# A change to a kernel

A Trainium2 kernel in raw Bass. Each change is traced through the code before it is run; then its result is given, and at the end why.

## The inputs

The reference program's inputs, by name, type and shape:

~~~text
L0_attn_x: float32 [2, 1024, 256]
L0_attn_norm_w: float32 [256]
L0_attn_norm_b: float32 [256]
L0_attn_x_proj_w: float32 [256, 256]
L0_attn_dt_proj_w: float32 [256, 128]
L0_attn_dt_proj_b: float32 [256]
L0_attn_A_log: float32 [256, 64]
L0_attn_D_param: float32 [256]
L0_attn_out_proj_w: float32 [256, 256]
L0_ffn_gate_w: float32 [64, 256]
L0_ffn_gate_bias: float32 [64]
L0_ffn_w_up_shared: float32 [256, 512]
L0_ffn_w_down_shared: float32 [512, 256]
L0_ffn_w1_experts: float32 [64, 256, 128]
L0_ffn_w2_experts: float32 [64, 128, 256]
~~~

## The kernel

This version passes the check below. Parts that the changes do not touch are left out, as marked.

~~~python
import numpy as np
import concourse.bass as bass
from concourse import mybir
from contextlib import ExitStack
P = 128
T = 2048
NBATCH = 2
L = T // NBATCH
D = 256
N = 64
RANK = 128
PERIOD = 64
EXPERTS, TOPK, GROUPS, TOPG = 64, 6, 8, 4
INTER, SHARED = 128, 512
SCALE = 2.5
EPS = 1e-5
BIG = 1e30
TT = T // P
BLK = 8
CH = D // BLK
PAIRS = CH // 2
SL = NBATCH * PAIRS
GRP = 8
PRE = 1
NPRE = PRE * SL
LATE = (BLK - 1) * SL + 7
COMB = 9
MPI = 15
MBUF = 3
NPAIR = MPI * (BLK - 1 - PRE)
NMT = 2 * NPAIR
NXT = NMT + 4
DLEAD, GLEAD, ULEAD = 2, 4, 3
SUB = 4
NPK = 4
NGS = 4
GSLEAD = 8
YSTEP = (0, 3, 6, 8, 10, 12, 14, 16, 16)
assert LATE == (BLK - 1) * SL + GSLEAD - 1 and NMT >= (T * TOPK + EXPERTS * (P - 1)) // P
PARTS = 3
ROWS = PARTS * 2 * SUB
RING = 12
def state_space_and_experts(nc, x, xprojT, dtT, vecs, A_l, outT, gateT, gbias, w_up, w_down, w_exp, out):
    f32, bf16 = mybir.dt.float32, mybir.dt.bfloat16
    i32, u32 = mybir.dt.int32, mybir.dt.uint32
    ALU, ACT, AX = mybir.AluOpType, mybir.ActivationFunctionType, mybir.AxisListType
    ctx = ExitStack()
    with ctx:
        def sb(name, shape, dt=f32):
            return ctx.enter_context(nc.sbuf_tensor(name, shape, dt))
        def sem(name):
            return ctx.enter_context(nc.semaphore(name))
        pk_d = nc.dram_tensor("pk_d", (NBATCH * D // (2 * SUB), P, 512), bf16, kind="Internal").ap()
        xg_d = nc.dram_tensor("xg_d", (NXT * P, D), f32, kind="Internal").ap()
        xs_d = nc.dram_tensor("xs_d", (T, D), f32, kind="Internal").ap()
        yg_d = nc.dram_tensor("yg_d", (NMT * P, D), f32, kind="Internal").ap()
        g_d = nc.dram_tensor("g_d", (D, NBATCH, L), f32, kind="Internal").ap()
        ys_d = nc.dram_tensor("ys_d", (D, NBATCH, L), f32, kind="Internal").ap()
        map_d = nc.dram_tensor("map_d", (2 * P, 1), u32, kind="Internal").ap()
        X = sb("X", [P, TT, D])
        XN = sb("XN", [P, TT, D])
# ... lines 62 to 65 left out
        emap = sb("emap", [1, 2 * P], u32)
        ident = sb("ident", [P, P])
# ... lines 68 to 70 left out
        CB = sb("CB", [P, NBATCH, PERIOD, 32])
        H = sb("H", [P, 2 * GRP, L])
        U = sb("U", [P, 4, L])
        GS = sb("GS", [P, 2, L])
        PK = sb("PK", [P, NPK, 512], bf16)
        sel = sb("sel", [P, SUB, P], bf16)
        YS = sb("YS", [P, 2, P])
        XG = sb("XG", [P, MBUF, 2, D])
        WE = sb("WE", [P, MBUF, 2, 2 * INTER + D])
        W1 = WE[:, :, :, 0:2 * INTER].rearrange("p a u (k i) -> p a u k i", k=2)
        W2 = WE[:, :, :, 2 * INTER:]
        XT = sb("XT", [P, 2, 2, P])
        RL = sb("RL", [P, 2, P])
        AS = sb("AS", [P, 2, P])
        YO = sb("YO", [P, MBUF, 2, D])
        ps = ctx.enter_context(nc.psum_tensor("ps", [P, 8, 512], f32))
# ... lines 87 to 111 left out
        OH = [H[:, 8 + k // 2, k % 2 * 512:(k % 2 + 1) * 512].bitcast(bf16) for k in range(TOPK)]
# ... lines 113 to 171 left out
        g_bcast = sem("g_bcast")
        a_ready = sem("a_ready")
        g_used = sem("g_used")
# ... lines 175 to 178 left out
        moe_T = sem("moe_T")
        moe_xT = sem("moe_xT")
        moe_L1 = sem("moe_L1")
        moe_relu = sem("moe_relu")
        moe_sq = sem("moe_sq")
        moe_L2 = sem("moe_L2")
        moe_out = sem("moe_out")
# ... lines 186 to 195 left out
        s_gs = [sem(f"g_rows_loaded{n}") for n in range(NGS)]
        g_stored = sem("g_stored")
        g_copied = sem("g_copied")
        s_we = [sem(f"experts_loaded{b}") for b in range(MBUF)]
        sel_ready = sem("sel_ready")
        s_ys = [sem(f"y_stored{b}") for b in range(2)]
        s_mx = [sem(f"moe_loaded{b}") for b in range(MBUF)]
        s_mo = [sem(f"moe_stored{b}") for b in range(MBUF)]
# ... lines 204 to 206 left out
        def row(n):
            return WE[:, n % RING // 4, n % 4 // 2, n % 2 * D:(n % 2 + 1) * D]
        def at_least_0(value):
            return max(value, 0) if isinstance(value, int) else value
        def vector_tile(i):
            return i < NPRE or i >= LATE or i % 4 == 3
        def on_gpsimd(it, c):
            return not vector_tile(it * SL + c) if isinstance(it, int) else c % 4 != 3
        def by_gpsimd(it, c):
            if isinstance(it, int):
                return sum(not vector_tile(i) for i in range(it * SL + c))
            return (it - PRE) * (SL // 4 * 3) + c // 4 * 3 + min(c % 4, 3)
        def by_vector(it, c):
            if isinstance(it, int):
                return sum(vector_tile(i) for i in range(it * SL + c))
            return NPRE + (it - PRE) * (SL // 4) + c // 4
        def by_dma(it, c):
            if isinstance(it, int):
                return sum(not vector_tile(i) and i % 2 == 0 for i in range(it * SL + c))
            return (it - PRE) * (SL // 2) + (c + 1) // 2
        def by_act(it, c):
            if isinstance(it, int):
                return sum(not vector_tile(i) and i % 4 == 1 for i in range(it * SL + c))
            return (it - PRE) * (SL // 4) + (c + 2) // 4
        def dma_slot(c):
            return c // 2 % NGS
        def act_slot(c):
            return c // 4 % 2
        def g_rows_dma(it, c):
            return on_gpsimd(it, c) and c % 2 == 0
        def g_copy_act(it, c):
            return on_gpsimd(it, c) and c % 4 == 1
        def two_g(it, c):
            return isinstance(it, int) and (it * SL + c < NPRE or it * SL + c >= LATE)
        def half_g(it, c):
            return not two_g(it, c) and not on_gpsimd(it, c)
        def a_tile(c):
            return ps[:, 2 * (c % 2):2 * (c % 2) + 2, :].rearrange("p a c -> p (a c)")
        def copy_step(i, k):
            return (29, 30)[k] if i == NPRE + 1 else i - (7, 5)[k]
        def g_order():
            order = []
            for step in range(-GLEAD, BLK * SL):
                for i, k in ((step + 2, 1), (step + 4, 0)):
                    if NPRE <= i < LATE and i % 4 == 3:
                        order.append((i, k))
                if 0 <= step + GLEAD < BLK * SL and two_g(0, step + GLEAD):
                    order.append((step + GLEAD, 0))
                for i in range(step, step + 10):
                    for k in range(2):
                        if NPRE <= i < LATE and i % 4 == 1 and copy_step(i, k) == step:
                            order.append((i, k))
            return order
        G_NO = {}
        spread_no = used = copied = 0
        for i, k in g_order():
            spread_no += 2 if two_g(0, i) else 1
            G_NO[i, k] = spread_no, used, copied
            used += 2 if two_g(0, i) else i % 4 == 3
            copied += not two_g(0, i) and i % 4 == 1
        G_USED, G_COPIED = used, copied
        def g_counts(it, c, k):
            if isinstance(it, int):
                return G_NO[it * SL + c, k]
            base = G_NO[3 * SL + c, k]
            return tuple((it - 3) * (SL * n // 2) + v for n, v in zip((2, 1, 1), base))
        def copies(it, s):
            n = it * SL + s if isinstance(it, int) else 3 * SL + s
            return [(k, i - n + s) for i in range(n, n + 10) for k in (1, 0)
                    if NPRE <= i < LATE and i % 4 == 1 and copy_step(i, k) == n]
        def beyond(it, c):
            return isinstance(it, int) and it * SL + c >= BLK * SL
        block = ctx.enter_context(nc.Block())
        JOBS = ([("xnT", q, "act") for q in range(8)] + [("logit", q, "act") for q in range(2)]
# ... lines 281 to 283 left out
        JN = {(k, q): n for n, (k, q, _) in enumerate(JOBS)}
        def job_bank(n):
            return n % 8 if n < 32 else 2 + (n - 32) % 6
        assert JN["dpre", 3] == 25 and JN["dt", 0] == 32
        SH_CUT = (14, 28, 2 * TT)
        STORED = [0, 6, 12, 18]
        def evac_no(n):
            return sum(1 for _, _, c in JOBS[:n + 1] if c == JOBS[n][2])
        @block.sync
        def _(sp):
# ... lines 294 to 319 left out
            sp.wait_ge(map_stored, 32)
            sp.dma_start(emap[:, :], map_d.rearrange("a b -> b a")).then_inc(map_loaded, 16)
            sp.wait_ge(map_loaded, 16)
            def load_rates(block_no, b):
                sp.dma_start(Acur[:, b, :], Aneg[:, bass.ds(block_no * PAIRS, PAIRS)]).then_inc(s_acur[b], 16)
            def load_sub(block_no, q):
                sub = q // (PAIRS // SUB) * (D // (2 * SUB)) + q % (PAIRS // SUB)
                sp.dma_start(PK[:, q % NPK, :],
                             pk_d[bass.ds(block_no * (PAIRS // SUB) + sub, 1)].rearrange("s (c r) t -> (s r) c t", r=16))\
                    .then_inc(s_pk[q % NPK], 16)
            def load_g(block_no, c):
                b, pair = c // PAIRS % NBATCH, c % PAIRS
                for d2 in (1, 0):
                    sp.dma_start(gslot[dma_slot(c)][d2 * N:(d2 + 1) * N, :],
                                 g_d[bass.ds(block_no * CH + 2 * pair + d2, 1), b, :].broadcast_to((N, L)))\
                        .then_inc(s_gs[dma_slot(c)], 16)
# ... lines 336 to 356 left out
            sp.wait_ge(parts_stored, 16 * 24)
            sp.wait_ge(g_stored, 16 * 4)
            sp.wait_ge(xs_stored, 16)
            def load_expert(m, par):
                es = [sp.value_load(emap[0:1, bass.ds(m * 2 + u, 1)], min_val=0, max_val=EXPERTS - 1)
                      for u in range(2)]
                sp.dma_start(XG[:, par, :, :],
                             xg_d[bass.ds(m * 2 * P, 2 * P), :].rearrange("(u p) d -> p u d", p=P))\
                    .then_inc(s_mx[par], 16)
                for u in range(2):
                    sp.dma_start(WE[:, par, u, :],
                                 w_exp[bass.ds(es[u], 1)].rearrange("e p n -> (e p) n")).then_inc(s_we[par], 16)
            def store_group(F, blk, s):
                par = s // GRP % 2
                sp.wait_ge(y_evac, F + 1)
                b, half = (s // PAIRS), (s // GRP) % 2
                for d2 in range(2):
                    dst = ys_d.rearrange("(k w g q) b (r c) -> k w b q r g c", k=BLK, w=2, q=2, r=PERIOD)
                    dst = dst[bass.ds(blk, 1), half, b, d2].rearrange("k r g c -> (k r) g c")
                    src = YS[d2:P - 1 + d2:2, par, :].rearrange("r (g c) -> r g c", g=GRP)
                    sp.dma_start(dst, src).then_inc(s_ys[par], 16)
            def body(it, moe):
                for s in range(SL):
                    if s % PAIRS == 0:
                        if not beyond(it, s + PAIRS):
                            sp.wait_ge(scan_done, it * SL + s)
                            load_rates(it + s // PAIRS, 1 - s // PAIRS)
                    if s % SUB == 0:
                        q = s // SUB + NPK - 1
                        if not beyond(it, q * SUB):
                            sp.wait_ge(dt_bcast, it * SL + (q - NPK + 1) * SUB + 1)
                            load_sub(it + q // (SL // SUB), q % (SL // SUB))
                    c = s + GSLEAD
                    if not beyond(it, c) and g_rows_dma(it, c):
                        n = by_gpsimd(it, c - 2 * NGS)
                        sp.wait_ge(xs_stored, 16)
                        if not isinstance(n, int) or it * SL + c - 2 * NGS >= NPRE:
                            sp.wait_ge(u_pool, n + 3)
                        load_g(it + c // SL, c % SL)
                    if s % GRP == GRP - 1:
                        F = it * 4 + s // GRP - 1
                        if not (isinstance(F, int) and F < 0):
                            ps_, pblk = ((s - GRP), it) if s >= GRP else (s - GRP + SL, it - 1)
                            store_group(F, pblk, ps_)
                    if moe:
                        j = (s - 1) // 2
                        if s % 2 == 1 and j < MPI:
                            m = (it - PRE) * MPI + j
                            sp.wait_ge(moe_L2, m + 1)
                            load_expert(m + 2, (j + 2) % MBUF)
                        j = s // 2 - 2 if s % 2 == 0 else MPI - 1 if s == SL - 1 else -1
                        if j >= 0:
                            m = (it - PRE) * MPI + j
                            sp.wait_ge(moe_out, m + 3)
                            sp.dma_start(yg_d[bass.ds(m * 2 * P, 2 * P), :].rearrange("(u p) d -> p u d", p=P),
                                         YO[:, j % MBUF, :, :]).then_inc(s_mo[j % MBUF], 16)
            for it in range(PRE):
                body(it, False)
            sp.wait_ge(scattered, 16 * TT * TOPK)
            for m in range(MBUF - 1):
                load_expert(m, m)
            with sp.Fori(PRE, BLK - 1) as it:
                body(it, True)
            sp.dma_start(XN[:, :, :], xs_d.rearrange("(k p) d -> p k d", p=P)).then_inc(x_again, 16)
            sp.wait_ge(u_pool, by_gpsimd(BLK, 0) + 2)
            sp.dma_start(wo, outT).then_inc(wend_in, 16)
            body(BLK - 1, False)
            sp.wait_ge(y_filled, BLK * 4 - 1)
            for par in range(2):
                sp.wait_ge(s_ys[par], 32 * ((BLK * 4 - par) // 2))
            sp.dma_start(H[:, 4:6, :], ys_d[0:P, :, :]).then_inc(s_yT, 16)
            store_group(BLK * 4 - 1, BLK - 1, SL - GRP)
            for par in range(2):
                sp.wait_ge(s_ys[par], 32 * (BLK * 4 // 2))
            sp.wait_ge(s_yT, 16)
            sp.dma_start(H[:, 6:8, :], ys_d[P:2 * P, :, :]).then_inc(s_yT, 16)
            for k in range(TT):
                sp.wait_ge(out_ready, k + 1)
                sp.dma_start(out[k * P:(k + 1) * P, :], YO[:, k % 2, 0, :]).then_inc(s_os[k % 2], 16)
            for par in range(2):
                sp.wait_ge(s_os[par], 16 * TT // 2)
            for par in range(MBUF):
                sp.wait_ge(s_mo[par], 16 * (NPAIR // MBUF + 1))
                sp.wait_ge(s_mx[par], 16 * len(range(par, NPAIR + MBUF - 1, MBUF)))
                sp.wait_ge(s_we[par], 32 * len(range(par, NPAIR + MBUF - 1, MBUF)))
        @block.gpsimd
        def _(pool):
            nc.gpsimd.memset(CB[:, :, :, :], 0.0).then_inc(zero_set, 1)
            nc.gpsimd.memset(ident[:, :], 0.0).then_inc(pchain, 1)
            nc.gpsimd.memset(sel[:, :, :], 0.0).then_inc(pchain, 1)
            pool.wait_ge(pchain, 1)
            nc.gpsimd.affine_select(out=ident[:, :], in_=ident[:, :], compare_op=ALU.not_equal, fill=1.0,
                                    base=0, pattern=[[-1, P]], channel_multiplier=1).then_inc(consts, 1)
            nc.gpsimd.memset(tri, 1.0).then_inc(pchain, 1)
            nc.gpsimd.memset(ltri, 1.0).then_inc(pchain, 1)
            nc.gpsimd.memset(onesb, 1.0).then_inc(consts, 1)
            nc.gpsimd.memset(U[:, 0, 0:1], 0.0).then_inc(u_pool, 2)
            nc.gpsimd.memset(U[:, 0, 1:2], 0.0).then_inc(moe_L2, 1)
            nc.gpsimd.memset(U[:, 0, 2:3], 0.0).then_inc(moe_out, 2)
            for par in range(MBUF):
                nc.gpsimd.memset(U[:, 0, 3 + par:4 + par], 0.0).then_inc(s_mo[par], 16)
            nc.gpsimd.iota(iota_e, pattern=[[1, EXPERTS]], base=0, channel_multiplier=0,
                           allow_small_or_imprecise_dtypes=True).then_inc(consts, 1)
            nc.gpsimd.iota(small[:, 800:802], pattern=[[P, 2]], base=0, channel_multiplier=1,
                           allow_small_or_imprecise_dtypes=True).then_inc(consts, 1)
            pool.wait_ge(pchain, 4)
            tv = tri.rearrange("p (g h) -> p g h", g=GROUPS)
            nc.gpsimd.affine_select(out=tv, in_=tv, compare_op=ALU.is_gt, fill=0.0, base=0,
                                    pattern=[[1, GROUPS], [-1, GROUPS]], channel_multiplier=0)\
                .then_inc(consts, 1)
            nc.gpsimd.affine_select(out=ltri, in_=ltri, compare_op=ALU.is_gt, fill=0.0, base=0,
                                    pattern=[[1, P]], channel_multiplier=-1).then_inc(consts, 1)
            pool.wait_ge(consts, 6)
            for a in range(PARTS):
                for g in range(4):
                    pool.wait_ge(sel_ready, 4 * a + g)
                    v = sel[32 * g:32 * g + 32, :, :].rearrange("p j (h n) -> p j h n", h=2)
                    nc.gpsimd.affine_select(out=v, in_=v, compare_op=ALU.not_equal, fill=1.0, base=-2 * SUB * a,
                                            pattern=[[-2, SUB], [-1, 2], [0, N]], channel_multiplier=1)\
                        .then_inc(sel_ready, 1)
            pool.wait_ge(sel_ready, 4 * PARTS)
            def scatter(k, t):
                pool.indirect_dma_start(xg_d, bass.IndirectOffsetOnAxis(ap=slot[:, k, t:t + 1].bitcast(u32), axis=0),
                                        XN[:, t, :], None).then_inc(scattered, 16)
            def body(it):
                for s in range(SL):
                    c = s + GLEAD
                    if not beyond(it, c) and on_gpsimd(it, c):
                        rows = gslot[dma_slot(c)] if g_rows_dma(it, c) else GS[:, act_slot(c), :]
                        if g_rows_dma(it, c):
                            pool.wait_ge(s_gs[dma_slot(c)], (by_dma(it, c) - dma_slot(c)) * 32 // NGS + 32)
                        else:
                            pool.wait_ge(g_copied, 2 * by_act(it, c) + 2)
                        pool.wait_ge(scan_done, it * SL + c - 3)
                        b = c // PAIRS % NBATCH
                        nc.gpsimd.tensor_tensor(U[:, c % 4, :], rows, B2[:, b * L:(b + 1) * L],
                                                ALU.mult).then_inc(u_pool, 1)
            def add_shared(first, last):
                for t in range(first, last):
                    pool.wait_ge(sh_copied, t + 1)
                    nc.gpsimd.tensor_tensor(X[:, t, :], shared_out[t % 2], X[:, t, :], ALU.add).then_inc(sh_ready, 1)
            add_shared(0, TT - 4)
            pool.wait_ge(slots_ready, 1)
            pool.wait_ge(zeros_stored, 16 * ((NXT + 7) // 8 + 4))
            for k in range(TOPK):
                for t in range(TT):
# ... lines 503 to 509 left out
            body(BLK - 1)
            for par in range(MBUF):
                pool.wait_ge(s_mo[par], 16 * (NPAIR // MBUF + 1))
            for n in range(NPAIR, NPAIR + 2):
                pool.wait_ge(s_mx[n % MBUF], 16 * (n // MBUF + 1))
                pool.wait_ge(s_we[n % MBUF], 32 * (n // MBUF + 1))
            for t in range(TT):
                for k in range(TOPK):
                    n = t * TOPK + k
                    pool.wait_ge(comb, at_least_0(n - RING + 1))
                    pool.indirect_dma_start(row(n), None, yg_d,
                                            bass.IndirectOffsetOnAxis(ap=slot[:, k, t:t + 1].bitcast(u32), axis=0))\
                        .then_inc(s_g[n % RING], 16)
        @block.scalar
        def _(act):
# ... lines 525 to 539 left out
            for q in range(4):
                n = JN["dpre", q]
                act.wait_ge(job_done, n + 1)
                nc.scalar.copy(dpre[:, 512 * q:512 * q + 512], ps[:, job_bank(n), :]).then_inc(act_evac, 1)
            def shared_steps(first, last):
                for s in range(first, last):
                    q, i = s // 8, s % 8
                    if i < 4:
                        n = 4 * q + i
                        act.wait_ge(up_mm, n + 1)
                        nc.scalar.activation(ps[:, s % 2, :], ps[:, s % 2, :], ACT.Relu).then_inc(up_relu, 1)
                        act.wait_ge(up_relu, n + 1)
                        nc.scalar.activation(hid[i], ps[:, s % 2, :], ACT.Square).then_inc(up_sq, 1)
                    else:
                        t = 4 * q + i - 4
                        act.wait_ge(sh_mm, t + 1)
                        act.wait_ge(sh_ready, at_least_0(t - 1))
                        nc.scalar.copy(shared_out[t % 2], ps[:, s % 2, 0:D]).then_inc(sh_copied, 1)
            shared_steps(0, SH_CUT[1])
            for q in range(4):
# ... lines 560 to 563 left out
                for kind in range(2):
                    act.wait_ge(dt_ready_p, 2 * q + kind + 1)
                    act.wait_ge(parts_stored, 16 * STORED[q])
                    nc.scalar.copy(prt3[:, 2 * kind, :], dtg[:, kind, :]).then_inc(part1_ready, 1)
                for kind in range(2):
                    act.wait_ge(part2_ready, 2 * q + kind + 1)
                    nc.scalar.copy(prt3[:, 2 * kind + 1, :], res[:, kind, :]).then_inc(part1_ready, 1)
                if q == 0:
                    shared_steps(SH_CUT[1], SH_CUT[2])
            def decay(it, c):
                b, pair = c // PAIRS % NBATCH, c % PAIRS
                if pair == 0:
                    act.wait_ge(s_acur[b], (it + c // SL + 1) * 16)
                act.wait_ge(dt_bcast, it * SL + c + 1)
                nc.scalar.activation(a_tile(c), a_tile(c), ACT.Exp, scale=Acur[:, b, pair:pair + 1]).then_inc(a_ready, 1)
            def evac_group(F, par):
                if isinstance(F, int) and F < 0:
                    return
                act.wait_ge(y_filled, F + 1)
                act.wait_ge(s_ys[par], at_least_0((F - par) * 16))
                nc.scalar.copy(YS[:, par, :], ps[:, 7, 0:P]).then_inc(y_evac, 1)
            def body(it, moe):
                for s in range(SL):
                    if not beyond(it, s + DLEAD):
                        decay(it, s + DLEAD)
                    j = s // 2
                    m = (it - PRE) * MPI + j
                    if moe and s % 2 == 0 and 1 <= j <= MPI:
                        act.wait_ge(moe_L1, m)
                        nc.scalar.activation(RL[:, :, :], ps[:, 4, 0:2 * P].rearrange("p (u t) -> p u t", u=2), ACT.Relu)\
                            .then_inc(moe_relu, 1)
                        act.wait_ge(moe_relu, m)
                        act.wait_ge(moe_L2, m)
                        nc.scalar.activation(AS[:, :, :], RL[:, :, :], ACT.Square).then_inc(moe_sq, 1)
                    if moe and s % 2 == 0 and j < MPI:
                        act.wait_ge(moe_T, m + 1)
                        nc.scalar.copy(XT[:, :, :, :].rearrange("p u k t -> p (u k t)"), ps[:, 6, :]).then_inc(moe_xT, 1)
                    if moe and s % 2 == 1 and 1 <= j <= MPI:
                        act.wait_ge(moe_L2, m + 1)
                        act.wait_ge(s_mo[(j - 1) % MBUF], (it - PRE) * (16 * MPI // MBUF) + (j - 1) // MBUF * 16 + 16)
                        nc.scalar.copy(YO[:, (j - 1) % MBUF, :, :].rearrange("p u d -> p (u d)"), ps[:, 6, :])\
                            .then_inc(moe_out, 1)
                    for k, c in copies(it, s):
                        act.wait_ge(g_bcast, g_counts(it, c, k)[0])
                        if k == 0 and not (isinstance(it, int) and it * SL + c - 8 < NPRE):
                            act.wait_ge(u_pool, by_gpsimd(it, c - 8) + 3)
                        nc.scalar.copy(GS[:, act_slot(c), 512 * k:512 * k + 512], ps[:, 5, :]).then_inc(g_copied, 1)
                    if s % GRP == GRP - 1:
                        evac_group(it * 4 + s // GRP - 1, (s // GRP - 1) % 2)
            for c in range(DLEAD):
                decay(0, c)
            for it in range(PRE):
                body(it, False)
# ... lines 617 to 621 left out
        def _(dve):
            count = [0]
            def link(ins):
                count[0] += 1
                ins.then_inc(chain, 1)
                dve.wait_ge(chain, count[0])
            V = nc.vector
# ... lines 629 to 668 left out
            for q in range(4):
                n = JN["B", q]
                dve.wait_ge(job_done, n + 1)
                V.tensor_copy(B2[:, 512 * q:512 * q + 512], ps[:, job_bank(n), :]).then_inc(dve_evac, 1)
            dve.wait_ge(a_exp, 1)
            V.tensor_scalar(Aneg[:, 0:P], Aneg[:, 0:P], -1.0, None, ALU.mult).then_inc(aneg_ready, 1)
# ... lines 675 to 762 left out
            for q in range(4):
# ... lines 764 to 769 left out
                dve.wait_ge(dve_evac, evac_no(n))
                V.scalar_tensor_tensor(e_t, z_t, -1.0, z_t, ALU.mult, ALU.min).then_inc(z_ready, 1)
                dve.wait_ge(e_ready, 2 * q + 2)
                link(V.tensor_scalar(u_t, e_t, 1.0, None, ALU.add))
                link(V.scalar_tensor_tensor(u_t, u_t, -1.0, e_t, ALU.add, ALU.subtract))
                link(V.tensor_tensor(l_t, l_t, u_t, ALU.subtract))
                V.scalar_tensor_tensor(dtg[:, 0, :], z_t, 0.0, l_t, ALU.max, ALU.add).then_inc(dt_ready_p, 1)
                dve.wait_ge(dt_ready_p, 2 * q + 1)
                dve.wait_ge(g_stored, 16 * q)
# ... lines 779 to 791 left out
            dve.wait_ge(slots_ready, 1)
            def product(it, c, k):
                b = c // PAIRS % NBATCH
                dve.wait_ge(g_bcast, g_counts(it, c, k)[0])
                if two_g(it, c):
                    V.tensor_tensor(U[:, c % 4, :].rearrange("p (a c) -> p a c", a=2), ps[:, 4:6, :],
                                    B2[:, b * L:(b + 1) * L].rearrange("p (a c) -> p a c", a=2), ALU.mult)\
                        .then_inc(g_used, 2)
                else:
                    V.tensor_tensor(U[:, c % 4, 512 * k:512 * k + 512], ps[:, 5, :],
                                    B2[:, b * L + 512 * k:b * L + 512 * k + 512], ALU.mult).then_inc(g_used, 1)
            def scan(it, s):
                i = it * SL + s
                if isinstance(it, int) and i == GRP:
                    dve.wait_ge(parts_stored, 16 * 24)
                    dve.wait_ge(g_stored, 16 * 4)
                if s % GRP == 0:
                    dve.wait_ge(y_filled, at_least_0(it * 4 + s // GRP - 1))
                if on_gpsimd(it, s):
                    dve.wait_ge(u_pool, by_gpsimd(it, s) + 3)
                else:
                    dve.wait_ge(g_used, 2 * by_vector(it, s) + 2)
                dve.wait_ge(a_ready, i + 1)
                V.tensor_tensor_scan(H[:, (s // GRP % 2) * GRP + s % GRP, :],
                                     a_tile(s), U[:, s % 4, :], 0.0, ALU.mult, ALU.add).then_inc(scan_done, 1)
            def body(it, moe):
                for s in range(SL):
                    scan(it, s)
                    if not beyond(it, s + 1) and half_g(it, s + 1):
                        product(it, s + 1, 1)
                    if not beyond(it, s + ULEAD) and not on_gpsimd(it, s + ULEAD):
                        product(it, s + ULEAD, 0)
                    if isinstance(it, int) and it == BLK - 1 and s >= COMB:
                        for n in range(TT * TOPK * (s - COMB) // (SL - COMB), TT * TOPK * (s - COMB + 1) // (SL - COMB)):
                            combine(n)
            def combine(n):
                t, k = n // TOPK, n % TOPK
                dve.wait_ge(s_g[n % RING], 16 * (n // RING + 1))
                if n:
                    dve.wait_ge(comb, n)
                else:
                    dve.wait_ge(x_again, 16)
                V.scalar_tensor_tensor(XN[:, t, :], row(n), wn[:, t, k:k + 1], XN[:, t, :], ALU.mult, ALU.add)\
                    .then_inc(comb, 1)
# ... lines 836 to 850 left out
            for t in range(TT):
                dve.wait_ge(fin_mm, t + 1)
                if t < 2:
                    dve.wait_ge(s_mo[t % 2], 16 * (NPAIR // MBUF + 1))
                else:
                    dve.wait_ge(s_os[t % 2], 16 * (t // 2))
# ... lines 857 to 859 left out
        def _(pe):
# ... lines 861 to 939 left out
            pe.wait_ge(act_evac, evac_no(JN["dpre", 3]))
            def y_rows(F, s, first, last):
                b = s // PAIRS
                hb = H[:, (s // GRP % 2) * GRP:(s // GRP % 2) * GRP + GRP, :]\
                    .rearrange("p g (c r) -> p g c r", r=PERIOD)
                if first == 0:
                    pe.wait_ge(scan_done, (F + 1) * GRP)
                    pe.wait_ge(y_evac, F)
                for i in range(first, last):
                    for j in range(4):
                        o = ps[32 * j:32 * j + 32, 7, 0:P].rearrange("p (g c) -> p g c", g=GRP)
                        ins = mm(o, CB[:, b, 16 * j + i, :], hb[:, :, :, 16 * j + i], start=(i == 0), stop=(i == 15))
                if last == 16:
                    ins.then_inc(y_filled, 1)
            def parts_for(it, c):
                q = c // SUB
                pe.wait_ge(s_pk[q % NPK], (it * (SL // SUB // NPK) + q // NPK + 1) * 16)
            def spread(g, c, bank):
                return mm(ps[:, bank, :], sel[32 * g:32 * g + ROWS, c % SUB, :],
                          PK[32 * g:32 * g + ROWS, c // SUB % NPK, :], start=True, stop=True)
            def bcast_dt(it, c):
                parts_for(it, c)
                pe.wait_ge(scan_done, at_least_0(it * SL + c - 1))
                spread(0, c, 2 * (c % 2))
                spread(1, c, 2 * (c % 2) + 1).then_inc(dt_bcast, 1)
            def bcast_g(it, c, k):
                parts_for(it, c)
                if isinstance(it, int) and it * SL + c == LATE:
                    pe.wait_ge(moe_relu, NPAIR)
                _, used, copied = g_counts(it, c, k)
                pe.wait_ge(g_used, used)
                if not isinstance(copied, int) or copied:
                    pe.wait_ge(g_copied, copied)
                if two_g(it, c):
                    spread(2, c, 4)
                    spread(3, c, 5).then_inc(g_bcast, 2)
                else:
                    spread(2 + k, c, 5).then_inc(g_bcast, 1)
            def body(it, moe):
                for s in range(SL):
                    j = s // 2
                    m = (it - PRE) * MPI + j
                    par = j % MBUF
                    if not beyond(it, s + DLEAD):
                        bcast_dt(it, s + DLEAD)
                    if not beyond(it, s + 2) and half_g(it, s + 2):
                        bcast_g(it, s + 2, 1)
                    if not beyond(it, s + GLEAD) and half_g(it, s + GLEAD):
                        bcast_g(it, s + GLEAD, 0)
                    if moe and s % 2 == 0 and 1 <= j <= MPI:
                        pe.wait_ge(moe_xT, m)
                        pe.wait_ge(s_we[(j - 1) % MBUF], (m - 1 - (j - 1) % MBUF) // MBUF * 32 + 32)
                        for u in range(2):
                            for k in range(2):
                                ins = mm(ps[:, 4, u * P:(u + 1) * P], W1[:, (j - 1) % MBUF, u, k, :], XT[:, u, k, :],
                                         start=(k == 0), stop=(k == 1))
                        ins.then_inc(moe_L1, 1)
                    if moe and s % 2 == 1 and 1 <= j <= MPI:
                        pe.wait_ge(moe_sq, m)
                        pe.wait_ge(moe_xT, m + (j < MPI))
                        for u in range(2):
                            ins = mm(ps[:, 6, u * D:(u + 1) * D], AS[:, u, :], W2[:, (j - 1) % MBUF, u, :],
                                     start=True, stop=True)
                        ins.then_inc(moe_L2, 1)
                    F = it * 4 + s // GRP - 1
                    if not (isinstance(F, int) and F < 0) and s % GRP < GRP - 1:
                        y_rows(F, (s // GRP * GRP - GRP) % SL, YSTEP[s % GRP], YSTEP[s % GRP + 1])
                    if moe and s % 2 == 0 and j < MPI:
                        pe.wait_ge(s_mx[par], (m - par) // MBUF * 16 + 16)
                        pe.wait_ge(moe_out, m + 1 + (j == 0))
                        for n in range(4):
                            ins = nc.tensor.transpose(ps[:, 6, n * P:(n + 1) * P],
                                                      XG[:, par, n // 2, n % 2 * P:(n % 2 + 1) * P], ident[:, :])
                        ins.then_inc(moe_T, 1)
                    if not beyond(it, s + GLEAD) and two_g(it, s + GLEAD):
                        bcast_g(it, s + GLEAD, 0)
                    for k, c in copies(it, s):
                        bcast_g(it, c, k)
            pe.wait_ge(sel_ready, 12)
            bcast_g(0, 0, 0)
            for c in range(DLEAD):
# ... lines 1021 to 1026 left out
                body(it, True)
            body(BLK - 1, False)
            y_rows(BLK * 4 - 1, SL - GRP, 0, 16)
            pe.wait_ge(g_used, G_USED)
            pe.wait_ge(g_copied, G_COPIED)
            pe.wait_ge(wend_in, 16)
            pe.wait_ge(z2_ready, 4)
            for t in range(TT):
# ... lines 1035 to 1040 left out
def kernel(**inputs):
# ... lines 1042 to 1046 left out
    def rows(m):
        return m.reshape(2, P, -1).transpose(1, 0, 2)
# ... lines 1049 to 1064 left out
    args = [nc.dram_tensor(k, v.shape, mybir.dt.from_np(v.dtype), kind="ExternalInput").ap() for k, v in arrays.items()]
    args.append(nc.dram_tensor("out_dram", (T, D), mybir.dt.float32, kind="ExternalOutput").ap())
# ... lines 1067 to 1070 left out
~~~

## The check

Each version is built for the chip and then run in the instruction-level simulator with its race detector on. The run must end, and the outputs must be finite and agree with the reference within bounds. A version can fail by a data race, a semaphore race, a deadlock, NaN or inf, wrong values, a read of memory that it has not written, or a refusal by the build. The simulator fills memory that was never written with NaN and refuses most reads of bytes that still belong to an earlier tile.

## Change 1, to the kernel above

~~~diff
--- before.py
+++ after.py
@@ -35,7 +35,7 @@
 NPK = 4
 NGS = 4
 GSLEAD = 8
-YSTEP = (0, 3, 6, 8, 10, 12, 14, 16, 16)
+YPART = {1: (0, 6), 3: (6, 11), 5: (11, 16)}
 assert LATE == (BLK - 1) * SL + GSLEAD - 1 and NMT >= (T * TOPK + EXPERTS * (P - 1)) // P
 PARTS = 3
 ROWS = PARTS * 2 * SUB
@@ -196,6 +196,7 @@
         s_gs = [sem(f"g_rows_loaded{n}") for n in range(NGS)]
         g_stored = sem("g_stored")
         g_copied = sem("g_copied")
+        ga_bcast = sem("ga_bcast")
         s_we = [sem(f"experts_loaded{b}") for b in range(MBUF)]
         sel_ready = sem("sel_ready")
         s_ys = [sem(f"y_stored{b}") for b in range(2)]
@@ -243,36 +244,10 @@
         def a_tile(c):
             return ps[:, 2 * (c % 2):2 * (c % 2) + 2, :].rearrange("p a c -> p (a c)")
         def copy_step(i, k):
-            return (29, 30)[k] if i == NPRE + 1 else i - (7, 5)[k]
-        def g_order():
-            order = []
-            for step in range(-GLEAD, BLK * SL):
-                for i, k in ((step + 2, 1), (step + 4, 0)):
-                    if NPRE <= i < LATE and i % 4 == 3:
-                        order.append((i, k))
-                if 0 <= step + GLEAD < BLK * SL and two_g(0, step + GLEAD):
-                    order.append((step + GLEAD, 0))
-                for i in range(step, step + 10):
-                    for k in range(2):
-                        if NPRE <= i < LATE and i % 4 == 1 and copy_step(i, k) == step:
-                            order.append((i, k))
-            return order
-        G_NO = {}
-        spread_no = used = copied = 0
-        for i, k in g_order():
-            spread_no += 2 if two_g(0, i) else 1
-            G_NO[i, k] = spread_no, used, copied
-            used += 2 if two_g(0, i) else i % 4 == 3
-            copied += not two_g(0, i) and i % 4 == 1
-        G_USED, G_COPIED = used, copied
-        def g_counts(it, c, k):
-            if isinstance(it, int):
-                return G_NO[it * SL + c, k]
-            base = G_NO[3 * SL + c, k]
-            return tuple((it - 3) * (SL * n // 2) + v for n, v in zip((2, 1, 1), base))
+            return {(NPRE + 1, 0): 28, (NPRE + 1, 1): 29, (NPRE + 5, 0): 30}.get((i, k), i - 8 + 2 * k)
         def copies(it, s):
             n = it * SL + s if isinstance(it, int) else 3 * SL + s
-            return [(k, i - n + s) for i in range(n, n + 10) for k in (1, 0)
+            return [(k, i - n + s) for i in range(n, n + 10) for k in range(2)
                     if NPRE <= i < LATE and i % 4 == 1 and copy_step(i, k) == n]
         def beyond(it, c):
             return isinstance(it, int) and it * SL + c >= BLK * SL
@@ -357,12 +332,13 @@
             sp.wait_ge(parts_stored, 16 * 24)
             sp.wait_ge(g_stored, 16 * 4)
             sp.wait_ge(xs_stored, 16)
-            def load_expert(m, par):
-                es = [sp.value_load(emap[0:1, bass.ds(m * 2 + u, 1)], min_val=0, max_val=EXPERTS - 1)
-                      for u in range(2)]
+            def load_inputs(m, par):
                 sp.dma_start(XG[:, par, :, :],
                              xg_d[bass.ds(m * 2 * P, 2 * P), :].rearrange("(u p) d -> p u d", p=P))\
                     .then_inc(s_mx[par], 16)
+            def load_weights(m, par):
+                es = [sp.value_load(emap[0:1, bass.ds(m * 2 + u, 1)], min_val=0, max_val=EXPERTS - 1)
+                      for u in range(2)]
                 for u in range(2):
                     sp.dma_start(WE[:, par, u, :],
                                  w_exp[bass.ds(es[u], 1)].rearrange("e p n -> (e p) n")).then_inc(s_we[par], 16)
@@ -398,23 +374,26 @@
                         if not (isinstance(F, int) and F < 0):
                             ps_, pblk = ((s - GRP), it) if s >= GRP else (s - GRP + SL, it - 1)
                             store_group(F, pblk, ps_)
-                    if moe:
-                        j = (s - 1) // 2
-                        if s % 2 == 1 and j < MPI:
-                            m = (it - PRE) * MPI + j
-                            sp.wait_ge(moe_L2, m + 1)
-                            load_expert(m + 2, (j + 2) % MBUF)
-                        j = s // 2 - 2 if s % 2 == 0 else MPI - 1 if s == SL - 1 else -1
-                        if j >= 0:
-                            m = (it - PRE) * MPI + j
-                            sp.wait_ge(moe_out, m + 3)
-                            sp.dma_start(yg_d[bass.ds(m * 2 * P, 2 * P), :].rearrange("(u p) d -> p u d", p=P),
-                                         YO[:, j % MBUF, :, :]).then_inc(s_mo[j % MBUF], 16)
+                    if moe and s % 2 == 1:
+                        i = s // 2
+                        m = (it - PRE) * MPI + i
+                        if i < MPI:
+                            sp.wait_ge(moe_L2, m + (i == 0))
+                            load_weights(m + 1, (i + 1) % MBUF)
+                            if i:
+                                sp.wait_ge(moe_T, m)
+                            load_inputs(m + 2, (i + 2) % MBUF)
+                        for j in ((i - 2,) if i < MPI else (i - 2, i - 1)):
+                            if j >= 0:
+                                sp.wait_ge(moe_out, m - i + j + 3)
+                                sp.dma_start(yg_d[bass.ds((m - i + j) * 2 * P, 2 * P), :].rearrange("(u p) d -> p u d", p=P),
+                                             YO[:, j % MBUF, :, :]).then_inc(s_mo[j % MBUF], 16)
             for it in range(PRE):
                 body(it, False)
             sp.wait_ge(scattered, 16 * TT * TOPK)
-            for m in range(MBUF - 1):
-                load_expert(m, m)
+            load_inputs(0, 0)
+            load_weights(0, 0)
+            load_inputs(1, 1)
             with sp.Fori(PRE, BLK - 1) as it:
                 body(it, True)
             sp.dma_start(XN[:, :, :], xs_d.rearrange("(k p) d -> p k d", p=P)).then_inc(x_again, 16)
@@ -438,7 +417,7 @@
             for par in range(MBUF):
                 sp.wait_ge(s_mo[par], 16 * (NPAIR // MBUF + 1))
                 sp.wait_ge(s_mx[par], 16 * len(range(par, NPAIR + MBUF - 1, MBUF)))
-                sp.wait_ge(s_we[par], 32 * len(range(par, NPAIR + MBUF - 1, MBUF)))
+                sp.wait_ge(s_we[par], 32 * len(range(par, NPAIR + 1, MBUF)))
         @block.gpsimd
         def _(pool):
             nc.gpsimd.memset(CB[:, :, :, :], 0.0).then_inc(zero_set, 1)
@@ -510,9 +489,7 @@
             body(BLK - 1)
             for par in range(MBUF):
                 pool.wait_ge(s_mo[par], 16 * (NPAIR // MBUF + 1))
-            for n in range(NPAIR, NPAIR + 2):
-                pool.wait_ge(s_mx[n % MBUF], 16 * (n // MBUF + 1))
-                pool.wait_ge(s_we[n % MBUF], 32 * (n // MBUF + 1))
+            pool.wait_ge(s_we[NPAIR % MBUF], 32 * (NPAIR // MBUF + 1))
             for t in range(TT):
                 for k in range(TOPK):
                     n = t * TOPK + k
@@ -586,30 +563,33 @@
                 for s in range(SL):
                     if not beyond(it, s + DLEAD):
                         decay(it, s + DLEAD)
-                    j = s // 2
-                    m = (it - PRE) * MPI + j
-                    if moe and s % 2 == 0 and 1 <= j <= MPI:
+                    i = s // 2
+                    m = (it - PRE) * MPI + i
+                    if moe and s % 2 == 0 and i >= 2:
+                        outputs(it, m - 2, i - 2)
+                    if moe and s % 2 == 0 and 1 <= i <= MPI:
                         act.wait_ge(moe_L1, m)
                         nc.scalar.activation(RL[:, :, :], ps[:, 4, 0:2 * P].rearrange("p (u t) -> p u t", u=2), ACT.Relu)\
                             .then_inc(moe_relu, 1)
                         act.wait_ge(moe_relu, m)
-                        act.wait_ge(moe_L2, m)
+                        act.wait_ge(moe_L2, m + (i == 1))
                         nc.scalar.activation(AS[:, :, :], RL[:, :, :], ACT.Square).then_inc(moe_sq, 1)
-                    if moe and s % 2 == 0 and j < MPI:
+                    if moe and s % 2 == 0 and i < MPI:
                         act.wait_ge(moe_T, m + 1)
                         nc.scalar.copy(XT[:, :, :, :].rearrange("p u k t -> p (u k t)"), ps[:, 6, :]).then_inc(moe_xT, 1)
-                    if moe and s % 2 == 1 and 1 <= j <= MPI:
-                        act.wait_ge(moe_L2, m + 1)
-                        act.wait_ge(s_mo[(j - 1) % MBUF], (it - PRE) * (16 * MPI // MBUF) + (j - 1) // MBUF * 16 + 16)
-                        nc.scalar.copy(YO[:, (j - 1) % MBUF, :, :].rearrange("p u d -> p (u d)"), ps[:, 6, :])\
-                            .then_inc(moe_out, 1)
                     for k, c in copies(it, s):
-                        act.wait_ge(g_bcast, g_counts(it, c, k)[0])
+                        act.wait_ge(ga_bcast, 2 * by_act(it, c) + k + 1)
                         if k == 0 and not (isinstance(it, int) and it * SL + c - 8 < NPRE):
                             act.wait_ge(u_pool, by_gpsimd(it, c - 8) + 3)
                         nc.scalar.copy(GS[:, act_slot(c), 512 * k:512 * k + 512], ps[:, 5, :]).then_inc(g_copied, 1)
-                    if s % GRP == GRP - 1:
+                    if moe and s == SL - 1:
+                        outputs(it, m - 1, MPI - 1)
+                    if s % GRP == 5:
                         evac_group(it * 4 + s // GRP - 1, (s // GRP - 1) % 2)
+            def outputs(it, m, j):
+                act.wait_ge(moe_L2, m + 2)
+                act.wait_ge(s_mo[j % MBUF], (it - PRE) * (16 * MPI // MBUF) + j // MBUF * 16 + 16)
+                nc.scalar.copy(YO[:, j % MBUF, :, :].rearrange("p u d -> p (u d)"), ps[:, 6, :]).then_inc(moe_out, 1)
             for c in range(DLEAD):
                 decay(0, c)
             for it in range(PRE):
@@ -792,13 +772,14 @@
             dve.wait_ge(slots_ready, 1)
             def product(it, c, k):
                 b = c // PAIRS % NBATCH
-                dve.wait_ge(g_bcast, g_counts(it, c, k)[0])
                 if two_g(it, c):
+                    dve.wait_ge(g_bcast, 2 * by_vector(it, c) + 2)
                     V.tensor_tensor(U[:, c % 4, :].rearrange("p (a c) -> p a c", a=2), ps[:, 4:6, :],
                                     B2[:, b * L:(b + 1) * L].rearrange("p (a c) -> p a c", a=2), ALU.mult)\
                         .then_inc(g_used, 2)
                 else:
-                    V.tensor_tensor(U[:, c % 4, 512 * k:512 * k + 512], ps[:, 5, :],
+                    dve.wait_ge(g_bcast, 2 * by_vector(it, c) + k + 1)
+                    V.tensor_tensor(U[:, c % 4, 512 * k:512 * k + 512], ps[:, 4, :],
                                     B2[:, b * L + 512 * k:b * L + 512 * k + 512], ALU.mult).then_inc(g_used, 1)
             def scan(it, s):
                 i = it * SL + s
@@ -963,58 +944,77 @@
                 spread(0, c, 2 * (c % 2))
                 spread(1, c, 2 * (c % 2) + 1).then_inc(dt_bcast, 1)
             def bcast_g(it, c, k):
+                v = by_vector(it, c)
                 parts_for(it, c)
-                if isinstance(it, int) and it * SL + c == LATE:
-                    pe.wait_ge(moe_relu, NPAIR)
-                _, used, copied = g_counts(it, c, k)
-                pe.wait_ge(g_used, used)
-                if not isinstance(copied, int) or copied:
-                    pe.wait_ge(g_copied, copied)
                 if two_g(it, c):
+                    pe.wait_ge(g_used, 2 * v)
+                    if it * SL + c >= LATE:
+                        pe.wait_ge(moe_relu, NPAIR)
+                        pe.wait_ge(g_copied, 2 * by_act(BLK, 0))
                     spread(2, c, 4)
                     spread(3, c, 5).then_inc(g_bcast, 2)
                 else:
-                    spread(2 + k, c, 5).then_inc(g_bcast, 1)
+                    pe.wait_ge(g_used, 2 * v + k)
+                    spread(2 + k, c, 4).then_inc(g_bcast, 1)
+            def bcast_ga(it, c, k):
+                a = by_act(it, c)
+                parts_for(it, c)
+                if isinstance(it, int) and it * SL + c == NPRE + 1:
+                    pe.wait_ge(g_used, 2 * NPRE)
+                if k or not isinstance(a, int) or a:
+                    pe.wait_ge(g_copied, 2 * a + k)
+                spread(2 + k, c, 5).then_inc(ga_bcast, 1)
             def body(it, moe):
                 for s in range(SL):
-                    j = s // 2
-                    m = (it - PRE) * MPI + j
-                    par = j % MBUF
+                    i = s // 2
+                    base = (it - PRE) * MPI
                     if not beyond(it, s + DLEAD):
                         bcast_dt(it, s + DLEAD)
-                    if not beyond(it, s + 2) and half_g(it, s + 2):
-                        bcast_g(it, s + 2, 1)
-                    if not beyond(it, s + GLEAD) and half_g(it, s + GLEAD):
-                        bcast_g(it, s + GLEAD, 0)
-                    if moe and s % 2 == 0 and 1 <= j <= MPI:
-                        pe.wait_ge(moe_xT, m)
-                        pe.wait_ge(s_we[(j - 1) % MBUF], (m - 1 - (j - 1) % MBUF) // MBUF * 32 + 32)
+                    for k, c in ((1, s + 2), (0, s + GLEAD)):
+                        if not beyond(it, c) and half_g(it, c):
+                            if moe and 1 <= i:
+                                pe.wait_ge(moe_relu, base + min(i, MPI))
+                            elif isinstance(it, int) and it == BLK - 1:
+                                pe.wait_ge(moe_relu, NPAIR)
+                            bcast_g(it, c, k)
+                    if s % 2 == 1:
+                        for k, c in copies(it, s):
+                            bcast_ga(it, c, k)
+                    if moe and s % 2 == 0 and 2 <= i:
+                        second_layer(base + i - 2, (i - 2) % MBUF, base + min(i, MPI))
+                    if moe and s % 2 == 0 and 1 <= i <= MPI:
+                        c = s + 3 - s % 4
+                        pe.wait_ge(g_used, 2 * by_vector(it, c) + 1 + s % 4 // 2)
+                        pe.wait_ge(moe_xT, base + i)
+                        pe.wait_ge(s_we[(i - 1) % MBUF], (base + i - 1 - (i - 1) % MBUF) // MBUF * 32 + 32)
                         for u in range(2):
                             for k in range(2):
-                                ins = mm(ps[:, 4, u * P:(u + 1) * P], W1[:, (j - 1) % MBUF, u, k, :], XT[:, u, k, :],
+                                ins = mm(ps[:, 4, u * P:(u + 1) * P], W1[:, (i - 1) % MBUF, u, k, :], XT[:, u, k, :],
                                          start=(k == 0), stop=(k == 1))
                         ins.then_inc(moe_L1, 1)
-                    if moe and s % 2 == 1 and 1 <= j <= MPI:
-                        pe.wait_ge(moe_sq, m)
-                        pe.wait_ge(moe_xT, m + (j < MPI))
-                        for u in range(2):
-                            ins = mm(ps[:, 6, u * D:(u + 1) * D], AS[:, u, :], W2[:, (j - 1) % MBUF, u, :],
-                                     start=True, stop=True)
-                        ins.then_inc(moe_L2, 1)
-                    F = it * 4 + s // GRP - 1
-                    if not (isinstance(F, int) and F < 0) and s % GRP < GRP - 1:
-                        y_rows(F, (s // GRP * GRP - GRP) % SL, YSTEP[s % GRP], YSTEP[s % GRP + 1])
-                    if moe and s % 2 == 0 and j < MPI:
-                        pe.wait_ge(s_mx[par], (m - par) // MBUF * 16 + 16)
-                        pe.wait_ge(moe_out, m + 1 + (j == 0))
+                    if moe and s % 2 == 0 and i < MPI:
+                        pe.wait_ge(s_mx[i % MBUF], (base + i - i % MBUF) // MBUF * 16 + 16)
+                        pe.wait_ge(moe_out, base + max(i - 1, 0) + 2)
                         for n in range(4):
                             ins = nc.tensor.transpose(ps[:, 6, n * P:(n + 1) * P],
-                                                      XG[:, par, n // 2, n % 2 * P:(n % 2 + 1) * P], ident[:, :])
+                                                      XG[:, i % MBUF, n // 2, n % 2 * P:(n % 2 + 1) * P], ident[:, :])
                         ins.then_inc(moe_T, 1)
+                    F = it * 4 + s // GRP - 1
+                    if not (isinstance(F, int) and F < 0) and s % GRP in YPART:
+                        y_rows(F, (s // GRP * GRP - GRP) % SL, *YPART[s % GRP])
+                    if moe and s == SL - 1:
+                        second_layer(base + MPI - 1, (MPI - 1) % MBUF, base + MPI)
                     if not beyond(it, s + GLEAD) and two_g(it, s + GLEAD):
                         bcast_g(it, s + GLEAD, 0)
-                    for k, c in copies(it, s):
-                        bcast_g(it, c, k)
+                    if s % 2 == 0:
+                        for k, c in copies(it, s):
+                            bcast_ga(it, c, k)
+            def second_layer(m, par, copied):
+                pe.wait_ge(moe_sq, m + 1)
+                pe.wait_ge(moe_xT, copied)
+                for u in range(2):
+                    ins = mm(ps[:, 6, u * D:(u + 1) * D], AS[:, u, :], W2[:, par, u, :], start=True, stop=True)
+                ins.then_inc(moe_L2, 1)
             pe.wait_ge(sel_ready, 12)
             bcast_g(0, 0, 0)
             for c in range(DLEAD):
@@ -1027,8 +1027,8 @@
                 body(it, True)
             body(BLK - 1, False)
             y_rows(BLK * 4 - 1, SL - GRP, 0, 16)
-            pe.wait_ge(g_used, G_USED)
-            pe.wait_ge(g_copied, G_COPIED)
+            pe.wait_ge(g_used, 2 * by_vector(BLK, 0))
+            pe.wait_ge(g_copied, 2 * by_act(BLK, 0))
             pe.wait_ge(wend_in, 16)
             pe.wait_ge(z2_ready, 4)
             for t in range(TT):
~~~

### Trace

1. Hunks in order.
- `YSTEP` becomes `YPART`: y rows (bank 7) now run at s%8 = 1, 3, 5.
- New semaphore `ga_bcast`. `copy_step` is changed, and `g_order`, `G_NO` and `g_counts` are removed.
- `load_expert` splits into `load_inputs` (XG, `s_mx`) and `load_weights` (WE, `s_we`, emap).
- Sync body: new waits on `moe_L2`, `moe_T` and `moe_out`. The final `s_we` count changes.
- Pool: the final waits on `s_mx` are removed and one `s_we` wait stays.
- Scalar: `outputs` moves two steps later, the Square wait becomes `m + (i == 1)`, copies wait on `ga_bcast`, and `evac_group` runs at s%8 = 5.
- Vector: half products read bank 4 and count `g_bcast` by vector tiles.
- Tensor: `bcast_g` (bank 4), `bcast_ga` (bank 5), `second_layer` two steps later (bank 6), new bank 4 waits, final counts.

2. Do the copy steps cover each ACT tile once? NPRE = 32 and LATE = 231. Tile 33 has steps 28 and 29. Tile 37 has 30 and 31. Tile 41 has 33 and 35. Tile 229 has 221 and 223, still in it = 6. The `range(n, n + 10)` window spans an offset of at most 8. The order is 33k0, 33k1, 37k0, 37k1, and so on, so `2 * by_act + k + 1` matches the increments of `ga_bcast`. Each tile is copied once.

3. Is bank 5 free for tile 33 at step 28? `pe.wait_ge(g_used, 2 * NPRE)` asks for 64. DVE gives 64 after `product` of tile 31, at its step 28, whose broadcast PE issued at step 27. That can be met. Later spreads wait `g_copied` 2a + k, so each waits for the previous copy. At LATE, bank 5 waits `g_copied, 2 * by_act(BLK, 0)`, which is every copy.

4. Bank 4 holds half spreads and L1. Take a middle trip, s = 4 (i = 2). L1 has c = 7 and waits `g_used` 2v + 1, which is k = 0 of tile 7, spread at s = 3. At s = 6, c = 7 and the wait is 2v + 2, which is k = 1, spread at s = 5. At s = 30, c = 31 and the wait is 2v + 2. In the other direction, a spread at odd s waits `moe_relu, base + min(i, MPI)`, and base + i L1 results exist by then. At s = 1 the previous trip's s = 31 has already waited for base + 15. Bank 4 is kept apart both ways.

5. `load_inputs(m + 2)` writes XG slot (m + 2)%3, last used by m - 1. For i > 0 `moe_T` ≥ m covers transposes up to m - 1. For i = 0 `moe_L2` ≥ m + 1 covers L2(m - 1), hence its transposes. The last load is index 91, rows 23296 to 23551, inside NXT·P = 23552.

6. `moe_L2` needs exact values. Pool gives it one at the start: `nc.gpsimd.memset(U[:, 0, 1:2], 0.0).then_inc(moe_L2, 1)`. Each `second_layer(n)` adds one, so after L2(n) the value is n + 2. `load_weights(m + 1)` overwrites the slot of m - 2 and waits `moe_L2, m + (i == 0)`. Value m means L2(m - 2) is done. At i = 0 the value base + 1 means L2(base - 1) is done, and it was issued at s = 31. These waits can all be met.

7. `outputs(it, m, j)` waits `moe_L2, m + 2`, which is L2(m). At s = 2i, ACT calls it with m - 2, and PE issues `second_layer(base + i - 2)` at the same step. For i = 15 this gives 13, and s = 31 gives 14. `moe_out` starts at 2, and the stores wait index + 3. At s = 31 both 13 and 14 are stored. The counts agree.

8. How does the Square wait read? `act.wait_ge(moe_L2, m + (i == 1))`, with `m = (it - PRE) * MPI + i`. For i = 2 in the first trip m = 2. The square for index 1 overwrites AS of index 0, and value 2 means L2(0) is done. PE does L2(0) at s = 4 before L1(1). That holds.

9. Now i = 1 at it = 1: base = 0 and m = 1. The square is of index 0. The wait is `moe_L2` ≥ 1 + 1 = 2. The value is 1 from the memset, and 2 comes only from L2(0). Who issues L2(0)? PE's `if moe and s % 2 == 0 and 2 <= i: second_layer(base + i - 2, ...)` at s = 4 begins with `pe.wait_ge(moe_sq, m + 1)`, that is `moe_sq` ≥ 1. The only printed increment of `moe_sq` is `.then_inc(moe_sq, 1)` on the Square that ACT holds behind its wait. The two wait on each other.

10. Could another increment bring `moe_L2` to 2? The pool memset and `second_layer` are the only printed ones. The starting value 1 is also what the old code needed: it used `moe_L2, m + 1` before copying the output of index m - 1. The same shift holds in the new `outputs`. In sync the extra one sits at i = 0, where m = base. In ACT at i = 1, m is already base + 1, so the plain m would cover L2(base - 1), and the extra one asks for L2(base) itself.

11. Is that point reached? ACT at s = 2 has `moe_L1` ≥ 1: PE's L1(0) needs `moe_xT` 1, copied by ACT at s = 0 after `moe_T` 1, and `s_we[0]` 32, loaded before the loop. Relu runs, `moe_relu` is 1, then ACT stops. PE continues through s = 3 only as far as `decay` permits. ACT's `decay` for tile s + 2 is first in a step, so later decays (s = 3 onward) are never issued. The scans then stop too, and PE halts at a scan or `moe_sq` wait. Nothing frees ACT.

12. Remaining places. `YPART` covers 0–6, 6–11 and 11–16. The increment is at s%8 = 5, which `evac_group` at s%8 = 5 awaits, and sync stores at 7. Pool's final `s_we[0]` wait is 32·31 = 992, equal to the 31 loads of indices 0, 3, …, 90. The transposes wait `moe_out` base + max(i - 1, 0) + 2. For i = 1 that is base + 2, already present. Lines 1021 to 1026 and 836 to 850 are left out and not guessed at.

13. Weighing. Step 9 gives a cycle on every schedule at the first expert trip: ACT needs L2(0), L2(0) needs the Square, and the Square is behind ACT's wait. Steps 2 to 7 show no earlier race in the pre-loop body. The forecast is a hang at it = 1, s = 2 on the scalar engine.

Verdict before the run: it deadlocks (chance of passing: 3 in 100).

### Result

The version deadlocked.

~~~text
DeadlockException: Deadlock detected!
simulate(): machine quiescent with 8 timeline(s) still parked — deadlock:
  Core 0: PE waits for ACT, ACT waits for PE.
  The program has branches, so an instruction said to be still to come may never run.
  Core 0: PE is stuck at I-5914 (EventSemaphore, just before kernel.py:1016): moe_sq (Sem156) is 0 and must be >= 1. ACT I-2909 (Activation, kernel.py:576) would add 1, but ACT is stuck at it; 14 more instructions would add to it.
  Core 0: ACT is stuck at I-2909 (Activation, kernel.py:576): moe_L2 (Sem157) is 1 and must be >= 2. PE I-5916 (Matmult, kernel.py:1016) would add 1, but comes 2 instructions after I-5914, where PE is stuck; 14 more instructions would add to it.
  Core 0: DVE is stuck at I-4178 (TensorScalarPtr, kernel.py:796): a_ready (Sem146) is 37 and must be >= 38. ACT I-2871 (Activation, kernel.py:555) adds 1 on each pass of its loop, and ACT is stuck in that loop at I-2909; 61 more instructions would add to it.
  Core 0: SP is stuck at I-7515 (FusedRegOps, just before kernel.py:340): moe_L2 (Sem157) is 1 and must be >= 2. PE I-5916 (Matmult, kernel.py:1016) would add 1, but comes 2 instructions after I-5914, where PE is stuck; 14 more instructions would add to it.
  Core 0: PL is stuck at I-2012 (RegisterAlu, just before kernel.py:471): g_copied (Sem178) is 5 and must be >= 6. ACT I-2898 (TensorCopy, kernel.py:584) adds 1 on each pass of its loop, and ACT is stuck in that 
~~~

## Trying a fix

Step 9 found it: ACT at line 576, the Square of index 0, holds `moe_L2` at 1 against 2, while PE at line 1016 holds `moe_sq` at 0 against 1. As step 10 says, plain `m` already covers the previous second layer, also in later trips.

~~~diff
--- before.py
+++ after.py
@@ -573,5 +573,5 @@
                             .then_inc(moe_relu, 1)
                         act.wait_ge(moe_relu, m)
-                        act.wait_ge(moe_L2, m + (i == 1))
+                        act.wait_ge(moe_L2, m)
                         nc.scalar.activation(AS[:, :, :], RL[:, :, :], ACT.Square).then_inc(moe_sq, 1)
                     if moe and s % 2 == 0 and i < MPI:
~~~

At `i == 1` the wait becomes base + 1, given by the pool memset or by the second layer at s = 31; at larger `i` it is unchanged. The kept wait also orders PE's first increment after the memset's. What the deadlock hid is the risk: bank 6 between s = 30 and 31 is guarded through `moe_sq`, after `outputs` in ACT order, and the closing lines are partly unprinted. The printed counts agree, so a pass is likelier. Chance of passing: 80 in 100.

The patched version passed the check.

The run bears out that the cycle was the fault and that no second one hid behind it: the `moe_sq` guard of bank 6 between s = 30 and 31 passed the race detector, though the patched version was not run on a chip. The patch cures the fault. It adds no order and gives up nothing of the change; the `i == 0` term in sync has the right base and needs no mending.

## Why change 1 failed

The rule comes from the code's counts: the Square must wait for the last reader of the bytes that it overwrites, never for the reader that it feeds. Before the change the same line waited for plain `m`, which protected `AS`. A chip would be harmed too: the Trainium skill's page "Debugging Trainium Hangs" names unsatisfiable semaphore waits as a cause, and no other printed line supplies the missing count.

The trace in hindsight. The forecast was right. Steps 9 and 10 decided it, and both hold. Step 11 left open whether PE "halts at a scan or `moe_sq` wait"; the message settles it as `moe_sq`. Its account of missing later decays fits `a_ready` 37, tiles 0 to 36. A statement in step 1 is false: it says that `outputs` and `second_layer` run two steps later. For index n both stood at `s` = 2n + 3 and now stand at `s` = 2n + 4, one step later, and those of index 14 stay at `s` = 31. The later steps use the right positions, so the forecast does not depend on it. The counts for banks 4 and 5, the stores and the loads in steps 2 to 7 and 12 stand in the patched version, so the simulator found no fault in them; that settles nothing about the chip.

To carry over. When a consumer is moved later in a software pipeline, recompute each buffer-reuse wait at the first trip from the semaphore's starting value, and check that it names the previous reader of the buffer and not the one that the guarded instruction itself must feed.
